# A change to a kernel

A Trainium2 kernel in Tile. Each change is traced through the code before it is run; then its result is given, and at the end why.

## The inputs

From the reference program:

~~~python
kernel_name = 'mk_xattn_ffn_d2_seqx_r8_8b9961'
~~~

The reference program's inputs, by name, type and shape:

~~~text
x: float32 [32, 64, 512]
ctx_4096: float32 [32, 64, 512]
mask_1x1xSxS2_ff0: float32 [1, 1, 64, 64]
L0_xattn_Wq_w: float32 [512, 512]
L0_xattn_Wq_b: float32 [512]
L0_xattn_Wk_w: float32 [512, 512]
L0_xattn_Wk_b: float32 [512]
L0_xattn_fn_w: float32 [512]
L0_xattn_qn_w: float32 [512]
L0_xattn_kn_w: float32 [512]
L0_ffn_c1_w: float32 [16, 512]
L0_ffn_c2_w: float32 [1792, 16]
L0_ffn_w1: float32 [1792, 512]
L0_ffn_w2t: float32 [1792, 512]
L1_xattn_Wq: float32 [4096, 512]
L1_xattn_Wk: float32 [1024, 512]
L1_xattn_Wv: float32 [1024, 512]
L1_xattn_Wo: float32 [512, 4096]
L1_xattn_q_norm_w: float32 [128]
L1_xattn_k_norm_w: float32 [128]
L1_ffn_weight: float32 [512, 512]
L1_ffn_bias: float32 [512]
L1_ffn_centroids: float32 [64, 512]
L1_ffn_assignments: int32 [512]
~~~

## The kernel

This version passes the check below. Parts that the changes do not touch are left out, as marked.

~~~python
from contextlib import ExitStack, contextmanager
import concourse.bass as bass
import concourse.tile as tile
from concourse import mybir
from concourse.masks import make_identity
from concourse._compat import with_exitstack
F32 = mybir.dt.float32
I32 = mybir.dt.int32
AF = mybir.ActivationFunctionType
ALU = mybir.AluOpType
AX = mybir.AxisListType
PSUM = bass.MemoryType.PSUM
P = 128
B = 32
S = 64
D = 512
C = D // P
NT = B * S // P
INTER = 1792
QW = 448
BLK = 32
NBQ = QW // BLK
HC = INTER // 2 // P
RANK = 16
G = 8
J = 4
HD = 128
NCL = 64
# ... lines 29 to 54 left out
):
    nc = tc.nc
    const = ctx.enter_context(tc.tile_pool(name="const", bufs=1))
    small = ctx.enter_context(tc.tile_pool(name="small", bufs=4))
    xpool = ctx.enter_context(tc.tile_pool(name="xpool", bufs=1))
    ident = const.tile([P, P], F32, name="ident")
    make_identity(nc, ident)
    ones = const.tile([P, 1], F32, name="ones")
    nc.vector.memset(ones, 1.0)
    eps5 = const.tile([P, 1], F32, name="eps5")
    nc.vector.memset(eps5, 1e-5)
    eps6 = const.tile([P, 1], F32, name="eps6")
    nc.vector.memset(eps6, 1e-6)
    down = const.tile([P, BLK], F32, name="down")
    nc.gpsimd.iota(
        down, pattern=[[-1, BLK]], base=BLK, channel_multiplier=0,
        allow_small_or_imprecise_dtypes=True,
    )
    XG = [xpool.tile([P, 4, D], F32, name=f"x_{i}", tag=f"x_{i}") for i in range(4)]
    X = [XG[t // 4][:, t % 4, :] for t in range(NT)]
    dram = ctx.enter_context(tc.tile_pool(name="dram", bufs=1, space=bass.MemoryType.DRAM))
    def ln_stats(mv, t):
        st = small.tile([P, 6], F32, name="st", tag="st")
        nc.vector.bn_stats(st, X[t])
        nc.vector.bn_aggr(mv, st)
    def ln_apply(xn, t, mean, rstd):
        nc.vector.tensor_scalar(xn, X[t], mean, rstd, ALU.subtract, ALU.mult)
    def layernorm(xn, t):
        mv = small.tile([P, 2], F32, name="mv", tag="mv")
        ln_stats(mv, t)
        rs = small.tile([P, 1], F32, name="rs", tag="rs")
        nc.scalar.activation(rs, mv[:, 1:2], AF.Sqrt, bias=eps5)
        nc.vector.reciprocal(rs, rs)
        ln_apply(xn, t, mv[:, 0:1], rs)
    def four_sums(eng, s, w11, w12, w21, w22, right, steps=(0, 1, 2, 3)):
        if right:
            pairs = ((w12, w11), (w22, s[0]), (w22, w12), (w21, s[1]))
        else:
            pairs = ((w21, w22), (s[0], w11), (w11, w21), (w12, s[1]))
        for k in steps:
            op = ALU.add if k == 0 and not right else ALU.subtract
            ins = eng.tensor_tensor(s[k], *pairs[k], op)
        return ins.ins
    ORDER = (1, 5, 6, 2, 7, 3, 4)
    UNUSED = {False: 2, True: 1}
    LEFT = {1: 0, 2: 1, 3: 7, 4: 3, 5: 4, 6: 5, 7: 6}
    RIGHT = {1: 0, 2: 2, 3: 3, 4: 7, 5: 4, 6: 5, 7: 6}
    def winograd(bank, mm, keep, put):
        b1 = bank()
        mm(1, b1, True)
        e1 = keep(0, b1)
        b2 = bank()
        mm(5, b2, True)
        e5 = keep(1, b2)
        mm(6, b1, False)
        u2 = keep(2, b1)
        b3 = bank()
        mm(2, b3, True)
        put(0, 0, b3, e1)
        mm(7, b1, False)
        put(1, 1, b1, e5)
        mm(3, b2, False)
        put(0, 1, b2, u2)
        mm(4, b1, False)
        put(1, 0, b1, None)
    def q_quarter(g, k):
        return wq1[g][:, 2 * (k % 2) : 2 * (k % 2) + 2, 256 * (k // 2) : 256 * (k // 2) + 256]
    def kv_quarter(p, k):
        return wkv1[2 * p + k % 2][:, 2 * (k // 2) : 2 * (k // 2) + 2, :]
    def o_quarter(g, k):
        return wo1[g][:, 2 * (k // 2) : 2 * (k // 2) + 2, 256 * (k % 2) : 256 * (k % 2) + 256]
    def kept(name, n):
        return [
            [dram.tile([P, 2, 256], F32, name=f"{name}_{g}_{k}", tag=f"{name}_{g}_{k}") for k in range(4)]
            for g in range(n)
        ]
    WQS, WKS, WOS = kept("wqs", G), kept("wks", G // 2), kept("wos", G)
    def transposed(ps, src):
        for c in range(C):
            nc.tensor.transpose(ps[:, c, :], src[:, c * P : (c + 1) * P], ident)
    with ExitStack() as l0:
        w1pool = l0.enter_context(tc.tile_pool(name="ffnw1", bufs=1, side="right"))
        C1R = w1pool.tile([P, C, 4, 32], F32, name="C1R")
        C2R = w1pool.tile([P, QW], F32, name="C2R")
        nc.vector.memset(C1R, 0.0)
        def place(n):
            return w1pool.tile([P, 2, QW], F32, name=n, tag=n)
        W1 = [[place(f"w1_{u}_{k}") for k in range(4)] for u in range(2)]
        for u in range(2):
            s = [place(f"w1s_{u}_{k}") for k in range(3)]
            W1[u] += [s[0], s[1], W1[u][UNUSED[True]], s[2]]
        prepool = l0.enter_context(tc.tile_pool(name="ffnprep", bufs=2, reuse_waits="tile"))
        W2S = [dram.tile([P, HC, 256], F32, name=f"w2s_{k}", tag=f"w2s_{k}") for k in range(4)]
        def prep(p, ps_t):
            xT = prepool.tile([P, C, 2 * P], F32, name=f"xT2_{p}", tag="xT2")
            for m in range(2):
                xn = prepool.tile([P, D], F32, name="xn2", tag="xn2")
                layernorm(xn, 2 * p + m)
                pt = ps_t.tile([P, C, P], F32, name="pt2", tag="pt")
                transposed(pt, xn)
                nc.scalar.copy(xT[:, :, m * P : (m + 1) * P], pt)
            pz = ps_t.tile([P, 2 * P], F32, name="pz", tag="pt")
            for c in range(C):
                nc.tensor.matmul(
                    pz, C1R[:, c].rearrange("p q r -> p (q r)"), xT[:, c, :],
                    start=c == 0, stop=c == C - 1,
                )
            z = prepool.tile([P, 2 * P], F32, name="z", tag="z", bufs=1)
            nc.scalar.copy(z, pz)
            return xT, z
        def sums(xT):
            q = [xT[:, 2 * k : 2 * k + 2, m * P : (m + 1) * P] for m in range(2) for k in range(2)]
            s = [prepool.tile([P, 2, P], F32, name=f"xs{k}", tag=f"xs{k}") for k in range(3)]
            q += [s[0], s[1], q[UNUSED[False]], s[2]]
            four_sums(nc.gpsimd, q[4:], *q[:4], False)
            return q
        with ExitStack() as pa:
            wpool = pa.enter_context(tc.tile_pool(name="l0w", bufs=1))
            wk = pa.enter_context(tc.tile_pool(name="l0work", bufs=2))
            ps_t = pa.enter_context(tc.tile_pool(name="ps_t", bufs=3, space=PSUM))
            ps_m = pa.enter_context(tc.tile_pool(name="ps_m", bufs=3, space=PSUM))
            ps_s = pa.enter_context(tc.tile_pool(name="ps_s", bufs=2, space=PSUM))
            WQ = wpool.tile([P, C, D], F32, name="WQ")
            WK = wpool.tile([P, C, D], F32, name="WK")
            bq = wpool.tile([P, D], F32, name="bq")
            bk = wpool.tile([P, D], F32, name="bk")
            fnb = wpool.tile([P, D], F32, name="fnb")
            colt = const.tile([P, 14], F32, name="colt")
            wqk = wpool.tile([P, C], F32, name="wqk")
            bmask = wpool.tile([P, P], F32, name="bmask")
# ... lines 185 to 187 left out
            def rows_of(i, ap):
                return ap[2 * i * P : (2 * i + 2) * P, :].rearrange("(a p) d -> p a d", p=P)
            def load_tokens(i):
                nc.sync.dma_start(XG[i // 2][:, 2 * (i % 2) : 2 * (i % 2) + 2, :], rows_of(i, x))
            def load_context(i):
                cn = wk.tile([P, 2, D], F32, name=f"cn_{i}", tag="cn", bufs=4)
                nc.sync.dma_start(cn, rows_of(i, cnat))
                return cn
            def load_turned(i):
                ct = wk.tile([P, C, 2 * P], F32, name=f"ct_{i}", tag="ct", bufs=2)
                nc.sync.dma_start(ct, cT[i // 2][:, :, 2 * P * (i % 2) : 2 * P * (i % 2 + 1)])
                return ct
            def norm_tokens(i, rs):
                mv = small.tile([P, 2, 2], F32, name="mv2", tag="mv2")
                for tt in range(2):
                    ln_stats(mv[:, tt, :], 2 * i + tt)
                nc.scalar.activation(rs, mv[:, :, 1], AF.Sqrt, bias=eps5)
                nc.vector.reciprocal(rs, rs)
                xn = wk.tile([P, 2, D], F32, name="xn", tag="xn")
                for tt in range(2):
                    ln_apply(xn[:, tt, :], 2 * i + tt, mv[:, tt, 0:1], rs[:, tt : tt + 1])
                return xn
            def norm_context(cn, rs):
                ss = small.tile([P, 2], F32, name="ss", tag="ss")
                for tt in range(2):
                    scr = wk.tile([P, D], F32, name="scr", tag="scr", bufs=1)
                    nc.scalar.activation(scr, cn[:, tt, :], AF.Square, accum_out=ss[:, tt : tt + 1])
                nc.scalar.activation(rs, ss, AF.Sqrt, bias=eps6, scale=1.0 / D)
                nc.vector.reciprocal(rs, rs)
            def norm(i, cn):
                rs = small.tile([P, 4], F32, name="rs4", tag="rs4")
                xn = norm_tokens(i, rs[:, 0:2])
                if i > 0:
                    norm_context(cn, rs[:, 2:4])
                return xn, rs
            def project(i, ct, xn, rs):
                kb = wk.tile([P, 2, D], F32, name=f"kb_{i}", tag="kb")
                qT = wk.tile([P, 2, C, P], F32, name=f"qT_{i}", tag="qT")
                sq = small.tile([P, 4], F32, name="sq4", tag="sq4")
                xT = wk.tile([P, 2, C, P], F32, name="xT", tag="xT")
                qb = wk.tile([P, 2, D], F32, name="qb", tag="qb", bufs=1)
                for tt in range(2):
                    pt = ps_t.tile([P, C, P], F32, name="pt", tag="pt")
# ... lines 231 to 235 left out
                for tt in range(2):
                    pk = ps_m.tile([P, D], F32, name="pk", tag="pm")
# ... lines 238 to 244 left out
                    scr = wk.tile([P, D], F32, name="scr", tag="scr", bufs=1)
                    nc.scalar.activation(scr, kb[:, tt, :], AF.Square, accum_out=sq[:, 2 + tt : 3 + tt])
                for tt in range(2):
                    pq = ps_m.tile([P, D], F32, name="pq", tag="pm")
# ... lines 249 to 251 left out
                    scr = wk.tile([P, D], F32, name="scr", tag="scr", bufs=1)
                    nc.scalar.activation(scr, qb[:, tt, :], AF.Square, accum_out=sq[:, tt : tt + 1])
                for tt in range(2):
                    pt = ps_t.tile([P, C, P], F32, name="ptq", tag="pt")
# ... lines 256 to 260 left out
            def attend0(i, cn, rs, kb, qT, sq):
                psc = ps_s.tile([P, 2, P], F32, name="psc", tag="psc")
                s1 = wk.tile([P, 2, P], F32, name="s1", tag="s1")
                for tt in range(2):
# ... lines 265 to 267 left out
                    pt = ps_t.tile([P, C, P], F32, name="ptk", tag="pt")
                    transposed(pt, kb[:, tt, :])
                    kT = wk.tile([P, C, P], F32, name="kT", tag="kT")
# ... lines 271 to 281 left out
                nm = small.tile([P, 2], F32, name="nm", tag="nm")
                nc.vector.tensor_reduce(nm, s1, AX.X, ALU.max, negate=True)
                sm = small.tile([P, 2], F32, name="sm", tag="sm")
# ... lines 285 to 290 left out
                pa_t = ps_t.tile([P, 2, P], F32, name="pa_t", tag="pt")
                for tt in range(2):
                    nc.tensor.transpose(pa_t[:, tt, :], s1[:, tt, :], ident)
                aT = wk.tile([P, 2, P], F32, name="aT", tag="aT")
                nc.scalar.copy(aT, pa_t)
                return (sm, aT), normed.ins
            def add_values(i, cn, sm, aT):
                for tt in range(2):
                    po = ps_m.tile([P, D], F32, name="po", tag="pm")
                    nc.tensor.matmul(po, aT[:, tt, :], cn[:, tt, :], start=True, stop=True)
                    xt = X[2 * i + tt]
                    nc.vector.scalar_tensor_tensor(xt, po, sm[:, tt : tt + 1], xt, ALU.mult, ALU.add)
            ct = {0: wk.tile([P, C, 2 * P], F32, name="ct_0", tag="ct", bufs=2)}
# ... lines 304 to 322 left out
            def started_behind(ins):
                n = len(nc.cur_bb.bb.instructions)
                yield
                for it in nc.cur_bb.bb.instructions[n:]:
                    if it.engine == mybir.EngineType.Pool:
                        tc.add_manual_dep(
                            it, ins.name,
                            mybir.DependencyInfo(mybir.DependencyClass.Sync, mybir.DependencyReason.DATA),
                        )
            def piece_of_w2(c):
                w = wpool.tile([P, 4, 256], F32, name=f"w2p_{c}", tag="w2p")
                s = wpool.tile([P, 3, 256], F32, name=f"w2t_{c}", tag="w2t")
                nc.sync.dma_start(w.rearrange("p (a b) d -> p a (b d)", a=2), w2[:, c : c + HC + 1 : HC, :])
                w = [w[:, k, :] for k in range(4)]
                s = [s[:, 0, :], s[:, 1, :], w[UNUSED[True]], s[:, 2, :]]
                def store():
                    for k in range(4):
                        nc.sync.dma_start(W2S[k][:, c, :], s[k])
                return lambda: four_sums(nc.gpsimd, s, *w, True), store
            NP = NT // 2
# ... lines 343 to 345 left out
            for i in range(NP + 2):
# ... lines 347 to 360 left out
                if 1 <= i < 5:
                    u, kk = (i - 1) // 2, (i - 1) % 2
                    for n in range(2):
                        nc.sync.dma_start(
                            W1[u][2 * kk + n],
                            w1[:, 2 * kk : 2 * kk + 2, (2 * u + n) * QW : (2 * u + n + 1) * QW],
# ... lines 367 to 380 left out
                if 1 <= i <= HC:
                    with started_behind(normed):
                        sum_up()
                        for n in range(*{3: (0, 2), 4: (2, 4), 5: (4, 6), 6: (6, 7), 7: (7, 8)}.get(i, (0, 0))):
                            w = W1[n // 4]
                            four_sums(nc.gpsimd, w[4:], *w[:4], True, (n % 4,))
            xT, z = prep(0, ps_t)
            xq = sums(xT)
        with ExitStack() as pb:
            wk = pb.enter_context(tc.tile_pool(name="ffnwork", bufs=2, reuse_waits="tile"))
            gpool = pb.enter_context(tc.tile_pool(name="ffng", bufs=1, reuse_waits="tile"))
            w2pool = pb.enter_context(
                tc.tile_pool(name="ffnw2", bufs=1, side="right", reuse_waits="tile")
            )
            ps_p = pb.enter_context(tc.tile_pool(name="ps_p", bufs=4, space=PSUM, reuse_waits="tile"))
            ps_t = pb.enter_context(tc.tile_pool(name="ps_t1", bufs=2, space=PSUM, reuse_waits="tile"))
            ps_i = pb.enter_context(tc.tile_pool(name="ps_i", bufs=1, space=PSUM, reuse_waits="tile"))
            W2 = [
                None if k == UNUSED[True] else w2pool.tile([P, HC, 256], F32, name=f"w2_{k}", tag=f"w2_{k}")
# ... lines 400 to 409 left out
            down_b = down[:, None, :].to_broadcast([P, 2 * NBQ, BLK])
            def chosen(z, u, m):
                pi = ps_i.tile([P, 2, 512], F32, name="pi", tag="pi")
                for n in range(2):
                    rows = slice(32 * (2 * u + n), 32 * (2 * u + n) + RANK)
                    with tc.high_priority(offset=100) if n == 1 else ExitStack():
                        nc.tensor.matmul(
                            pi[:, n, 0:QW], z[rows, m * P : (m + 1) * P], C2R[rows, :],
                            start=True, stop=True,
                        )
                pi = pi[:, :, 0:QW].rearrange("p n (a b) -> p n a b", b=BLK)
                mx = small.tile([P, 2, 2 * NBQ], F32, name="m", tag="m", bufs=2)
                nc.vector.tensor_reduce(mx[:, 0].rearrange("p (n a) -> p n a", n=2), pi, AX.X, ALU.max)
                e = wk.tile([P, 2 * NBQ, BLK], F32, name="e", tag="e", bufs=3)
                nc.vector.tensor_tensor(
                    e.rearrange("p (n a) b -> p n a b", n=2), pi,
                    mx[:, 0].rearrange("p (n a) -> p n a", n=2)[:, :, :, None].to_broadcast(
                        [P, 2, NBQ, BLK]
                    ),
                    ALU.is_equal,
                )
                nc.gpsimd.tensor_tensor(e, e, down_b, ALU.mult)
                nc.vector.tensor_reduce(mx[:, 1], e, AX.X, ALU.max)
                nc.vector.tensor_tensor(
                    e, e, mx[:, 1, :, None].to_broadcast([P, 2 * NBQ, BLK]), ALU.is_equal
                )
                return e.rearrange("p (n a) b -> p n (a b)", n=2)
            def front(xq, e, u):
                g = [gpool.tile([P, 2, QW], F32, name="g", tag="g", bufs=3) for m in range(2)]
                def mm(i, ps, first):
                    for c in range(2):
                        nc.tensor.matmul(
                            ps, xq[LEFT[i]][:, c, :], W1[u][RIGHT[i]][:, c, :],
                            start=first and c == 0, stop=c == 1, skip_group_check=True,
                        )
                def keep(n, ps):
                    h = wk.tile([P, QW], F32, name=f"hk{n}", tag="hk", bufs=3)
                    nc.scalar.copy(h, ps)
                    return h
                def put(m, n, ps, kept):
                    if (m, n) == (1, 1):
                        ps = keep(3, ps)
                    if kept is not None:
                        nc.vector.tensor_add(kept, ps, kept)
                        ps = kept
                    nc.vector.scalar_tensor_tensor(g[m][:, n, :], ps, 0.0, e[m][:, n], ALU.max, ALU.mult)
                winograd(lambda: ps_p.tile([P, QW], F32, name="ph", tag="pp"), mm, keep, put)
                return [t.rearrange("p n c -> p (n c)") for t in g]
            def turn(g, gq, u):
                for m in range(2):
                    gT = gpool.tile([P, HC, P], F32, name="gT", tag=f"gT{m}{u}")
                    for a, n in ((0, 4), (4, HC - 4)):
                        pt = ps_t.tile([P, n, P], F32, name="ptg", tag="pt")
                        for k in range(n):
                            nc.tensor.transpose(pt[:, k, :], g[m][:, (a + k) * P : (a + k + 1) * P], ident)
                        nc.scalar.copy(gT[:, a : a + n, :], pt)
                    gq[2 * m + u] = gT
            def back(p, gq, between=None):
                s = [gpool.tile([P, HC, P], F32, name=f"gs{k}", tag=f"gs{k}") for k in range(3)]
                q = gq + [s[0], s[1], gq[UNUSED[False]], s[2]]
                four_sums(nc.gpsimd, q[4:], *gq, False)
                def mm(i, ps, first):
                    for c in range(HC):
                        nc.tensor.matmul(
                            ps, q[LEFT[i]][:, c, :], W2[RIGHT[i]][:, c, :],
                            start=first and c == 0, stop=c == HC - 1, skip_group_check=True,
                        )
                    if i == ORDER[1] and between is not None:
                        between()
                def add(m, n, ps):
                    xq = X[2 * p + m][:, 256 * n : 256 * n + 256]
                    nc.vector.tensor_add(xq, xq, ps)
                def keep(n, ps):
                    add(*((0, 0), (1, 1), (0, 1))[n], ps)
                winograd(
                    lambda: ps_p.tile([P, 256], F32, name="po", tag="pp"), mm, keep,
                    lambda m, n, ps, kept: add(m, n, ps),
                )
            e = [chosen(z, 0, m) for m in range(2)]
            last = None
            for p in range(NP):
                if last is not None:
                    turn(last[1], last[0], 1)
                g = front(xq, e, 0)
                e = [chosen(z, 1, 0)]
                if last is None:
                    e.append(chosen(z, 1, 1))
                else:
                    back(p - 1, last[0], lambda: e.append(chosen(z, 1, 1)))
                if p + 1 < NP:
                    xT, z = prep(p + 1, ps_t)
                gq = [None] * 4
                turn(g, gq, 0)
                e_now = e
                if p + 1 < NP:
                    e = [chosen(z, 0, m) for m in range(2)]
                g = front(xq, e_now, 1)
                if p + 1 < NP:
                    xq = sums(xT)
                last = (gq, g)
            turn(last[1], last[0], 1)
            back(NP - 1, last[0])
    with ExitStack() as pc:
        wst = pc.enter_context(tc.tile_pool(name="l1w", bufs=1, side="right", reuse_waits="tile"))
        inputs = pc.enter_context(ExitStack())
        cpool = inputs.enter_context(tc.tile_pool(name="l1ctx", bufs=1, side="right", reuse_waits="tile"))
        wk = pc.enter_context(tc.tile_pool(name="l1work", bufs=2, reuse_waits="tile"))
        ps_j = pc.enter_context(tc.tile_pool(name="ps_j", bufs=3, space=PSUM, reuse_waits="tile"))
        ps_c = pc.enter_context(tc.tile_pool(name="ps_c", bufs=1, space=PSUM, reuse_waits="tile"))
        ps_v = pc.enter_context(tc.tile_pool(name="ps_v", bufs=1, space=PSUM, reuse_waits="tile"))
        ps_1 = pc.enter_context(tc.tile_pool(name="ps_1", bufs=2, space=PSUM, reuse_waits="tile"))
        msk = wk.tile([P, S], F32, name="msk", bufs=1)
# ... lines 522 to 524 left out
        wkc = wk.tile([P, 1], F32, name="wkc", bufs=1)
        nc.vector.tensor_mul(wkc, colt[:, 12:13], colt[:, 13:14])
        nc.vector.tensor_scalar(wkc, wkc, float(HD) ** -0.5, None, ALU.mult)
        ones32 = wk.tile([P, 32], F32, name="ones32", bufs=1)
        nc.vector.memset(ones32, 1.0)
        first_sums, context_sums, kv_products = [], [], []
        def load_weights(w_in, sums, n, T, right, tag, bufs):
            use = RIGHT if right else LEFT
            out = {
                i: wst.tile([P, 2, 256], F32, name=f"{tag}_{n}_{i}", tag=tag, bufs=bufs) for i in ORDER
# ... lines 535 to 548 left out
        def keep_sum(out, i, sums, n, right, last):
            k = (RIGHT if right else LEFT)[i] - 4
            if k >= 0:
                ins = nc.sync.dma_start(sums[n][k], out[i])
                tc.add_manual_dep(
                    ins.ins, last.ins.name,
                    mybir.DependencyInfo(mybir.DependencyClass.Sync, mybir.DependencyReason.DATA),
                    reason="stored after its use",
                )
        def bank():
            return ps_j.tile([P, 2, 256], F32, name="b", tag="pj")
        def products(out, lhs, rhs, first):
            for h in range(2):
                for c in range(2):
                    last = nc.tensor.matmul(
                        out[:, h, :], lhs(h, c), rhs(h, c),
                        start=first and h == 0 and c == 0, stop=c == 1, skip_group_check=True,
                    )
            return last
        def sbuf_keep(n, ps):
            e = wk.tile([P, 2, 256], F32, name=f"keep{n}", tag="keep", bufs=4)
            nc.scalar.copy(e, ps)
            return e
        def tokens(T):
            first = ExitStack() if T else tc.high_priority(offset=100)
            with first:
                return normed(T)
        def normed(T):
            xt = cpool.tile([P, C, 512], F32, name=f"xt_{T}", tag="xt")
            for a in range(4):
                xn = wk.tile([P, D], F32, name="xn1", tag="xn1")
                layernorm(xn, 4 * T + a)
                pt = ps_1.tile([P, C, P], F32, name="ptx", tag="p1")
# ... lines 582 to 585 left out
            s = [cpool.tile([P, 2, 256], F32, name=f"tx_{T}_{k}", tag=f"tx_{k}") for k in range(4)]
# ... lines 587 to 589 left out
        def context(T):
            ct = cpool.tile([P, C, 512], F32, name=f"ct_{T}", tag="ct")
            nc.sync.dma_start(ct, cT[T])
            v = ct.rearrange("p (h c) (t a k) -> p a h c t k", h=2, a=2, k=P)
            q = [v[:, a, h].rearrange("p c t k -> p t c k") for a in range(2) for h in range(2)]
            s = [cpool.tile([P, 2, 2, P], F32, name=f"sc_{T}_{k}", tag=f"sc_{k}") for k in range(4)]
            context_sums.append(four_sums(nc.gpsimd, s, *q, False))
            return q + s
        def project_kv(cts, gp, T):
            w = load_weights(kv_quarter, WKS, gp, T, True, "wkv", 6)
            kv = [wk.tile([P, 4, 2 * HD], F32, name=f"kv{k}", tag="kv", bufs=3) for k in range(2)]
            def mm(i, ps, first):
                last = products(ps, lambda h, c: cts[LEFT[i]][:, h, c, :], lambda h, c: w[i][:, c, :], first)
                kv_products.append(last.ins)
                if T == 0:
                    keep_sum(w, i, WKS, gp, True, last)
            def put(a, k, ps, kept):
                o = kv[k].rearrange("p (t a) c -> p a t c", a=2)[:, a]
                if kept is None:
                    nc.scalar.copy(o, ps)
                else:
                    nc.vector.tensor_add(o, ps, kept)
            winograd(bank, mm, sbuf_keep, put)
            return kv
        def project_q(xts, g, T):
            w = load_weights(q_quarter, WQS, g, T, False, "wq", 7)
            qT = wk.tile([P, 8, J, S], F32, name="qT1", tag="qT1", bufs=1)
            qsq = wk.tile([P, 8, J, S], F32, name="qsq", tag="qsq", bufs=1)
            def mm(i, ps, first):
                last = products(
                    ps, lambda h, c: w[i][:, c, h * HD : (h + 1) * HD],
                    lambda h, c: xts[RIGHT[i]][:, c, :], first,
                )
                if T == 0:
                    keep_sum(w, i, WQS, g, False, last)
            def quarter(t, hh, th):
                return t[:, 4 * th : 4 * th + 4, 2 * hh : 2 * hh + 2, :].rearrange("p b j t -> p j b t")
            def put(hh, th, ps, kept):
                o = quarter(qT, hh, th)
                ps = ps.rearrange("p j (b t) -> p j b t", t=S)
                if kept is None:
                    nc.scalar.copy(o, ps)
                else:
                    nc.vector.tensor_add(o, ps, kept.rearrange("p j (b t) -> p j b t", t=S))
                o = qT[:, 4 * th : 4 * th + 4, 2 * hh : 2 * hh + 2, :]
                nc.scalar.activation(
                    qsq[:, 4 * th : 4 * th + 4, 2 * hh : 2 * hh + 2, :], o, AF.Square
                )
            winograd(bank, mm, sbuf_keep, put)
            return qT, qsq
        def norms(kv, qsq):
            ksq = wk.tile([P, 4, HD], F32, name="ksq", tag="ksq", bufs=1)
            nc.scalar.activation(ksq, kv[:, :, 0:HD], AF.Square)
            ss = small.tile([P, 20], F32, name="ss20", tag="ss20")
            nc.vector.tensor_reduce(ss[:, 0:4], ksq, AX.X, ALU.add)
            pr = ps_1.tile([P, 512], F32, name="pr", tag="p1")
# ... lines 646 to 651 left out
            rt = wk.tile([P, 512], F32, name="rt", tag="rt", bufs=1)
            nc.scalar.activation(ss[:, 0:4], ss[:, 0:4], AF.Sqrt, bias=eps5, scale=1.0 / HD)
            nc.scalar.activation(rt, pr, AF.Sqrt, bias=eps5, scale=1.0 / HD)
            pt = ps_1.tile([P, 4, P], F32, name="prt", tag="p1")
# ... lines 656 to 663 left out
        def keys(kv, ss):
            kn = wk.tile([P, 4, HD], F32, name="kn", tag="ksq", bufs=1)
            nc.vector.tensor_mul(
                kn, kv[:, :, 0:HD], ss[:, 0:4, None].to_broadcast([P, 4, HD])
            )
            pt = ps_1.tile([P, 4, P], F32, name="ptk1", tag="p1")
            for a in range(4):
                nc.tensor.transpose(pt[:, a, :], kn[:, a, :], ident)
            kT = wk.tile([P, 512], F32, name="kT1", tag="kT1")
            nc.vector.tensor_scalar(kT, pt.rearrange("p a t -> p (a t)"), wkc, None, ALU.mult)
            return kT
        def softmax(h, qT, kT, ss):
            sc = ps_c.tile([P, 8, S], F32, name="sc", tag="sc")
# ... lines 677 to 685 left out
            pr = wk.tile([P, 8, S], F32, name="prob", tag="prob", bufs=3)
# ... lines 687 to 689 left out
            mx = small.tile([P, 2, 8], F32, name="mx", tag="mx")
# ... lines 691 to 695 left out
            def finish():
                nc.vector.tensor_reduce(mx[:, 1, :], pr, AX.X, ALU.add)
                nc.vector.reciprocal(mx[:, 1, :], mx[:, 1, :])
                nc.gpsimd.tensor_tensor(
                    pr, pr, mx[:, 1, :, None].to_broadcast([P, 8, S]), ALU.mult
                )
            return pr, finish
        def attend(oT, h, kv, pr):
            pt = ps_1.tile([P, 2, 2, P], F32, name="pta", tag="p1")
# ... lines 705 to 710 left out
            aT = wk.tile([P, 2, 2 * P], F32, name="aT1", tag="aT1", bufs=1)
            nc.scalar.copy(aT, pt.rearrange("p a b t -> p a (b t)"))
            pv = ps_v.tile([P, 2, 2, 2 * P], F32, name="pv", tag="pv")
# ... lines 714 to 723 left out
        def out_sums(oT):
            v = oT.rearrange("p (t a) (h c) k -> p a h t c k", a=2, h=2)
            q = [v[:, a, h] for a in range(2) for h in range(2)]
            s = [wk.tile([P, 2, 2, P], F32, name=f"so{k}", tag=f"so{k}", bufs=1) for k in range(4)]
            four_sums(nc.gpsimd, s, *q, False)
            return q + s
# ... lines 730 to 732 left out
            def mm(i, ps, first):
                last = products(ps, lambda h, c: ots[LEFT[i]][:, h, c, :], lambda h, c: w[i][:, c, :], first)
                if T == 0:
                    keep_sum(w, i, WOS, g, True, last)
            added = []
            def add(i, j, ps):
                added.append(nc.vector.tensor_add(xq[:, i, j], xq[:, i, j], ps).ins)
            def keep(n, ps):
                add(*((0, 0), (1, 1), (0, 1))[n], ps)
# ... lines 742 to 744 left out
        with tc.high_priority(offset=300):
# ... lines 746 to 751 left out
        last = None
        for n, (T, g) in enumerate(units):
# ... lines 754 to 760 left out
            oT = wk.tile([P, 4, J, P], F32, name="oT", tag="oT")
# ... lines 762 to 774 left out
        fpool = pc.enter_context(tc.tile_pool(name="l1ffn", bufs=1, side="right", reuse_waits="tile"))
        xT = [fpool.tile([P, C, P], F32, name=f"xT4_{t}") for t in range(NT)]
        WD = fpool.tile([P, C, D], F32, name="WD")
        CE = fpool.tile([P, C, NCL], F32, name="CE")
        bdb = wk.tile([P, D], F32, name="bdb", tag="rt", bufs=1)
        hits = fpool.tile([P, NCL], F32, name="hits")
        hit = fpool.tile([P, NT], F32, name="hit")
# ... lines 782 to 785 left out
        row = small.tile([NCL, 1], F32, name="row", tag="row", bufs=1)
# ... lines 787 to 789 left out
        asg_i = wk.tile([NCL, D], I32, name="asg_i", tag="prob", bufs=3)
        asg = wk.tile([NCL, D], F32, name="asg", tag="prob", bufs=3)
# ... lines 792 to 794 left out
        def clusters(t):
            xn = wk.tile([P, D], F32, name="xn1", tag="xn1")
            layernorm(xn, t)
            pt = ps_1.tile([P, C, P], F32, name="pt4", tag="p1")
            transposed(pt, xn)
            nc.scalar.copy(xT[t], pt)
            pl = ps_1.tile([P, NCL], F32, name="pl", tag="p1")
            for c in range(C):
                nc.tensor.matmul(pl, xT[t][:, c, :], CE[:, c, :], start=c == 0, stop=c == C - 1)
            nm = small.tile([P, 2], F32, name="nm4", tag="nm4")
            nc.vector.tensor_reduce(nm[:, 0:1], pl, AX.X, ALU.max)
            nc.vector.tensor_scalar(nm[:, 0:1], nm[:, 0:1], -10.0, None, ALU.mult)
            e = small.tile([P, NCL], F32, name="e4", tag="e4", bufs=2)
# ... lines 808 to 812 left out
        def dense(t):
            pd = ps_j.tile([P, D], F32, name="pd", tag="pj")
            for c in range(C):
                nc.tensor.matmul(pd, xT[t][:, c, :], WD[:, c, :], start=c == 0, stop=c == C - 1)
            y = wk.tile([P, D], F32, name="y", tag="keep", bufs=4)
            nc.vector.tensor_add(y, pd, bdb)
            nc.vector.scalar_tensor_tensor(y, y, hit[:, t : t + 1], X[t], ALU.mult, ALU.add)
            return y
        def choose(t, y):
            nc.vector.copy_predicated(X[t], rsel.bitcast(I32), y)
            nc.sync.dma_start(out[t * P : (t + 1) * P, :], X[t])
        EARLY = 4
# ... lines 825 to 830 left out
        pn = ps_1.tile([NCL, 1], F32, name="pn", tag="p1")
        nc.tensor.matmul(pn, hits, ones, start=True, stop=True)
        csel = small.tile([NCL, 1], F32, name="csel", tag="csel")
        nc.vector.tensor_scalar(csel, pn, 0.5, None, ALU.is_gt)
        cselb = small.tile([NCL, P], F32, name="cselb", tag="cselb", bufs=1)
        nc.vector.tensor_copy(cselb, csel.to_broadcast([NCL, P]))
        prs = ps_1.tile([P, D], F32, name="prs", tag="p1")
        nc.tensor.matmul(prs, cselb, asg, start=True, stop=True)
        rsel = wk.tile([P, D], F32, name="rsel", tag="ksq", bufs=1)
# ... lines 840 to 844 left out
def kernel(**inputs):
# ... lines 846 to 849 left out
    def rows(w):
        return w.T.reshape(-1, P, w.shape[0]).transpose(1, 0, 2)
    def by_chunk(v):
        return v.reshape(-1, P).T
# ... lines 854 to 889 left out
    for name, v in laid.items():
        v = np.ascontiguousarray(v)
        arrays[f"in_{name}"] = v
        args.append(
            nc.dram_tensor(f"in_{name}", v.shape, mybir.dt.from_np(v.dtype), kind="ExternalInput").ap()
        )
    args.append(nc.dram_tensor("out_0", (B * S, D), F32, kind="ExternalOutput").ap())
# ... lines 897 to 901 left out
~~~

## The check

Each version is built for the chip and then run in the instruction-level simulator with its race detector on. The run must end, and the outputs must be finite and agree with the reference within bounds. A version can fail by a data race, a semaphore race, a deadlock, NaN or inf, wrong values, a read of memory that it has not written, or a refusal by the build. The simulator fills memory that was never written with NaN and refuses most reads of bytes that still belong to an earlier tile. Tile gives a tile its slot at its first write; tiles of one tag take their slots in the order in which the code first writes them, while other ready work may be reordered; a deadlock over slots is found when the kernel is built.

## Change 1, to the kernel above

~~~diff
--- before.py
+++ after.py
@@ -6,6 +6,7 @@
 from concourse._compat import with_exitstack
 F32 = mybir.dt.float32
 I32 = mybir.dt.int32
+BF16 = mybir.dt.bfloat16
 AF = mybir.ActivationFunctionType
 ALU = mybir.AluOpType
 AX = mybir.AxisListType
@@ -70,6 +71,12 @@
         down, pattern=[[-1, BLK]], base=BLK, channel_multiplier=0,
         allow_small_or_imprecise_dtypes=True,
     )
+    downcol = const.tile([P, 1], F32, name="downcol")
+    for q in range(4):
+        nc.gpsimd.iota(
+            downcol[32 * q : 32 * q + 32, :], pattern=[[0, 1]], base=BLK, channel_multiplier=-1,
+            allow_small_or_imprecise_dtypes=True,
+        )
     XG = [xpool.tile([P, 4, D], F32, name=f"x_{i}", tag=f"x_{i}") for i in range(4)]
     X = [XG[t // 4][:, t % 4, :] for t in range(NT)]
     dram = ctx.enter_context(tc.tile_pool(name="dram", bufs=1, space=bass.MemoryType.DRAM))
@@ -137,18 +144,15 @@
         C1R = w1pool.tile([P, C, 4, 32], F32, name="C1R")
         C2R = w1pool.tile([P, QW], F32, name="C2R")
         nc.vector.memset(C1R, 0.0)
-        def place(n):
-            return w1pool.tile([P, 2, QW], F32, name=n, tag=n)
-        W1 = [[place(f"w1_{u}_{k}") for k in range(4)] for u in range(2)]
-        for u in range(2):
-            s = [place(f"w1s_{u}_{k}") for k in range(3)]
-            W1[u] += [s[0], s[1], W1[u][UNUSED[True]], s[2]]
+        W1 = [w1pool.tile([P, 2, 2 * QW], F32, name=f"w1_{k}", tag=f"w1_{k}") for k in range(4)]
+        w1s = [w1pool.tile([P, 2, 2 * QW], F32, name=f"w1s_{k}", tag=f"w1s_{k}") for k in range(3)]
+        W1 += [w1s[0], w1s[1], W1[UNUSED[False]], w1s[2]]
         prepool = l0.enter_context(tc.tile_pool(name="ffnprep", bufs=2, reuse_waits="tile"))
         W2S = [dram.tile([P, HC, 256], F32, name=f"w2s_{k}", tag=f"w2s_{k}") for k in range(4)]
         def prep(p, ps_t):
             xT = prepool.tile([P, C, 2 * P], F32, name=f"xT2_{p}", tag="xT2")
             for m in range(2):
-                xn = prepool.tile([P, D], F32, name="xn2", tag="xn2")
+                xn = prepool.tile([P, D], F32, name="xn2", tag="xn2", bufs=1)
                 layernorm(xn, 2 * p + m)
                 pt = ps_t.tile([P, C, P], F32, name="pt2", tag="pt")
                 transposed(pt, xn)
@@ -163,11 +167,37 @@
             nc.scalar.copy(z, pz)
             return xT, z
         def sums(xT):
-            q = [xT[:, 2 * k : 2 * k + 2, m * P : (m + 1) * P] for m in range(2) for k in range(2)]
+            q = [xT[:, 2 * k : 2 * k + 2, m * P : (m + 1) * P] for k in range(2) for m in range(2)]
             s = [prepool.tile([P, 2, P], F32, name=f"xs{k}", tag=f"xs{k}") for k in range(3)]
-            q += [s[0], s[1], q[UNUSED[False]], s[2]]
-            four_sums(nc.gpsimd, q[4:], *q[:4], False)
+            q += [s[0], s[1], q[UNUSED[True]], s[2]]
+            four_sums(nc.gpsimd, q[4:], *q[:4], True)
             return q
+        CHOICE = [dram.tile([4 * NBQ, 2 * P], BF16, name=f"choice_{p}", tag=f"choice_{p}") for p in range(NT // 2)]
+        def first_largest(pi, e, choice, n):
+            w, k = n * QW, n * NBQ
+            mx = small.tile([P, k], F32, name=f"m{n}", tag=f"m{n}", bufs=2)
+            e4 = e.rearrange("p (n a b) -> p n a b", n=n, b=BLK)
+            pi = pi.rearrange("p n (a b) -> p n a b", b=BLK)
+            mx3 = mx.rearrange("p (n a) -> p n a", n=n)
+            nc.vector.tensor_reduce(mx3, pi, AX.X, ALU.max)
+            nc.vector.tensor_tensor(
+                e4, pi, mx3[:, :, :, None].to_broadcast([P, n, NBQ, BLK]), ALU.is_equal
+            )
+            e3 = e.rearrange("p (a b) -> p a b", b=BLK)
+            nc.gpsimd.tensor_tensor(e3, e3, down[:, None, :].to_broadcast([P, k, BLK]), ALU.mult)
+            nc.vector.tensor_reduce(choice, e3, AX.X, ALU.max)
+        def key_product(out, z, m, q):
+            rows = slice(32 * q, 32 * q + RANK)
+            nc.tensor.matmul(out, z[rows, m * P : (m + 1) * P], C2R[rows, :], start=True, stop=True)
+        def keep_choice(p, choices, ps_t):
+            pt = ps_t.tile([4 * NBQ, 2 * P], F32, name="ptc", tag="pt")
+            for m in range(2):
+                nc.tensor.transpose(pt[:, m * P : (m + 1) * P], choices[m], ident)
+            ct = prepool.tile([4 * NBQ, 2 * P], BF16, name="choiceT", tag="choiceT", bufs=1)
+            nc.scalar.copy(ct, pt)
+            nc.sync.dma_start(CHOICE[p], ct)
+        def new_choices():
+            return [prepool.tile([P, 4 * NBQ], F32, name="choice", tag="choice", bufs=2) for _ in range(2)]
         with ExitStack() as pa:
             wpool = pa.enter_context(tc.tile_pool(name="l0w", bufs=1))
             wk = pa.enter_context(tc.tile_pool(name="l0work", bufs=2))
@@ -359,11 +389,12 @@
                         nc.sync.dma_start(C1R[:, :, q, 0:RANK], c1)
                         nc.sync.dma_start(C2R[32 * q : 32 * q + RANK, :], c2[:, q * QW : (q + 1) * QW])
                 if 1 <= i < 5:
-                    u, kk = (i - 1) // 2, (i - 1) % 2
-                    for n in range(2):
+                    cols_v = slice(QW * ((i - 1) // 2), QW * ((i - 1) // 2) + QW)
+                    for k in (2, 3) if i % 2 else (0, 1):
+                        h = 2 * QW * (k // 2)
                         nc.sync.dma_start(
-                            W1[u][2 * kk + n],
-                            w1[:, 2 * kk : 2 * kk + 2, (2 * u + n) * QW : (2 * u + n + 1) * QW],
+                            W1[k][:, :, cols_v],
+                            w1[:, 2 * (k % 2) : 2 * (k % 2) + 2, h + cols_v.start : h + cols_v.stop],
                         )
                 now = ready
                 if 0 < i < NP - 1:
@@ -382,18 +413,30 @@
                     with started_behind(normed):
                         sum_up()
                         for n in range(*{3: (0, 2), 4: (2, 4), 5: (4, 6), 6: (6, 7), 7: (7, 8)}.get(i, (0, 0))):
-                            w = W1[n // 4]
-                            four_sums(nc.gpsimd, w[4:], *w[:4], True, (n % 4,))
-            xT, z = prep(0, ps_t)
-            xq = sums(xT)
+                            w = [t[:, :, QW * (n // 4) : QW * (n // 4) + QW] for t in W1]
+                            four_sums(nc.gpsimd, w[4:], *w[:4], False, (n % 4,))
+                if i == 4:
+                    xT, z = prep(0, ps_t)
+                    choices = new_choices()
+                if 5 <= i <= NP:
+                    for q in range(2 * (i - 5), 2 * (i - 5) + 2):
+                        pi = ps_m.tile([P, 1, D], F32, name="pi0", tag="pm")[:, :, 0:QW]
+                        key_product(pi[:, 0], z, q // 4, q % 4)
+                        e = prepool.tile([P, D], F32, name="e0", tag="xn2", bufs=1)[:, 0:QW]
+                        first_largest(pi, e, choices[q // 4][:, NBQ * (q % 4) : NBQ * (q % 4) + NBQ], 1)
+                if i == NP:
+                    keep_choice(0, choices, ps_t)
+                    xq = sums(xT)
+            xT, z = prep(1, ps_t)
+        PARTS = ((0, 3), (3, HC - 3))
         with ExitStack() as pb:
             wk = pb.enter_context(tc.tile_pool(name="ffnwork", bufs=2, reuse_waits="tile"))
             gpool = pb.enter_context(tc.tile_pool(name="ffng", bufs=1, reuse_waits="tile"))
             w2pool = pb.enter_context(
                 tc.tile_pool(name="ffnw2", bufs=1, side="right", reuse_waits="tile")
             )
-            ps_p = pb.enter_context(tc.tile_pool(name="ps_p", bufs=4, space=PSUM, reuse_waits="tile"))
-            ps_t = pb.enter_context(tc.tile_pool(name="ps_t1", bufs=2, space=PSUM, reuse_waits="tile"))
+            ps_p = pb.enter_context(tc.tile_pool(name="ps_p", bufs=3, space=PSUM, reuse_waits="tile"))
+            ps_t = pb.enter_context(tc.tile_pool(name="ps_t1", bufs=1, space=PSUM, reuse_waits="tile"))
             ps_i = pb.enter_context(tc.tile_pool(name="ps_i", bufs=1, space=PSUM, reuse_waits="tile"))
             W2 = [
                 None if k == UNUSED[True] else w2pool.tile([P, HC, 256], F32, name=f"w2_{k}", tag=f"w2_{k}")
@@ -407,75 +450,75 @@
                     if k < 4
                     else W2S[k - 4],
                 )
-            down_b = down[:, None, :].to_broadcast([P, 2 * NBQ, BLK])
-            def chosen(z, u, m):
-                pi = ps_i.tile([P, 2, 512], F32, name="pi", tag="pi")
-                for n in range(2):
-                    rows = slice(32 * (2 * u + n), 32 * (2 * u + n) + RANK)
-                    with tc.high_priority(offset=100) if n == 1 else ExitStack():
-                        nc.tensor.matmul(
-                            pi[:, n, 0:QW], z[rows, m * P : (m + 1) * P], C2R[rows, :],
-                            start=True, stop=True,
+            def spread_choice(p, u):
+                c0, n = PARTS[u]
+                t = wk.tile([P, 2, n, 2 * P], BF16, name=f"ch{u}_{p}", tag=f"ch{u}", bufs=1)
+                d = CHOICE[p].rearrange("(i j b) t -> b i j t", i=2, b=4)
+                for b in range(4):
+                    for i in range(2):
+                        nc.sync.dma_start(
+                            t[32 * b : 32 * b + 32, i],
+                            d[b : b + 1, i, c0 : c0 + n].to_broadcast([32, n, 2 * P]),
                         )
-                pi = pi[:, :, 0:QW].rearrange("p n (a b) -> p n a b", b=BLK)
-                mx = small.tile([P, 2, 2 * NBQ], F32, name="m", tag="m", bufs=2)
-                nc.vector.tensor_reduce(mx[:, 0].rearrange("p (n a) -> p n a", n=2), pi, AX.X, ALU.max)
-                e = wk.tile([P, 2 * NBQ, BLK], F32, name="e", tag="e", bufs=3)
-                nc.vector.tensor_tensor(
-                    e.rearrange("p (n a) b -> p n a b", n=2), pi,
-                    mx[:, 0].rearrange("p (n a) -> p n a", n=2)[:, :, :, None].to_broadcast(
-                        [P, 2, NBQ, BLK]
-                    ),
-                    ALU.is_equal,
-                )
-                nc.gpsimd.tensor_tensor(e, e, down_b, ALU.mult)
-                nc.vector.tensor_reduce(mx[:, 1], e, AX.X, ALU.max)
-                nc.vector.tensor_tensor(
-                    e, e, mx[:, 1, :, None].to_broadcast([P, 2 * NBQ, BLK]), ALU.is_equal
-                )
-                return e.rearrange("p (n a) b -> p n (a b)", n=2)
-            def front(xq, e, u):
-                g = [gpool.tile([P, 2, QW], F32, name="g", tag="g", bufs=3) for m in range(2)]
+                return t
+            def chosen(z, m, choice):
+                pi = ps_i.tile([P, 4, 512], F32, name="pi", tag="pi")
+                for q in range(4):
+                    with tc.high_priority(offset=100) if q else ExitStack():
+                        key_product(pi[:, q, 0:QW], z, m, q)
+                for v in range(2):
+                    first_largest(
+                        pi[:, 2 * v : 2 * v + 2, 0:QW],
+                        wk.tile([P, 2 * QW], F32, name="e", tag="e"),
+                        choice[:, 2 * NBQ * v : 2 * NBQ * v + 2 * NBQ], 2,
+                    )
+            def front(xq, gq, ch, u):
+                c0, n = PARTS[u]
+                def bank():
+                    return ps_p.tile([P, n, P], F32, name="ph", tag="pp")
                 def mm(i, ps, first):
-                    for c in range(2):
-                        nc.tensor.matmul(
-                            ps, xq[LEFT[i]][:, c, :], W1[u][RIGHT[i]][:, c, :],
-                            start=first and c == 0, stop=c == 1, skip_group_check=True,
-                        )
-                def keep(n, ps):
-                    h = wk.tile([P, QW], F32, name=f"hk{n}", tag="hk", bufs=3)
+                    for c in range(n):
+                        for d in range(2):
+                            nc.tensor.matmul(
+                                ps[:, c, :], W1[LEFT[i]][:, d, (c0 + c) * P : (c0 + c + 1) * P],
+                                xq[RIGHT[i]][:, d, :],
+                                start=first and c == 0 and d == 0, stop=d == 1, skip_group_check=True,
+                            )
+                def keep(k, ps):
+                    h = wk.tile([P, n, P], F32, name=f"hk{k}", tag="hk", bufs=3)
                     nc.scalar.copy(h, ps)
                     return h
-                def put(m, n, ps, kept):
-                    if (m, n) == (1, 1):
+                def put(i, m, ps, kept):
+                    if (i, m) == (1, 1):
                         ps = keep(3, ps)
                     if kept is not None:
-                        nc.vector.tensor_add(kept, ps, kept)
-                        ps = kept
-                    nc.vector.scalar_tensor_tensor(g[m][:, n, :], ps, 0.0, e[m][:, n], ALU.max, ALU.mult)
-                winograd(lambda: ps_p.tile([P, QW], F32, name="ph", tag="pp"), mm, keep, put)
-                return [t.rearrange("p n c -> p (n c)") for t in g]
-            def turn(g, gq, u):
-                for m in range(2):
-                    gT = gpool.tile([P, HC, P], F32, name="gT", tag=f"gT{m}{u}")
-                    for a, n in ((0, 4), (4, HC - 4)):
-                        pt = ps_t.tile([P, n, P], F32, name="ptg", tag="pt")
-                        for k in range(n):
-                            nc.tensor.transpose(pt[:, k, :], g[m][:, (a + k) * P : (a + k + 1) * P], ident)
-                        nc.scalar.copy(gT[:, a : a + n, :], pt)
-                    gq[2 * m + u] = gT
-            def back(p, gq, between=None):
-                s = [gpool.tile([P, HC, P], F32, name=f"gs{k}", tag=f"gs{k}") for k in range(3)]
-                q = gq + [s[0], s[1], gq[UNUSED[False]], s[2]]
-                four_sums(nc.gpsimd, q[4:], *gq, False)
+                        nc.vector.tensor_add(ps, ps, kept)
+                    g = gq[2 * m + i][u]
+                    nc.vector.scalar_tensor_tensor(
+                        g, ch[:, i, :, m * P : (m + 1) * P], downcol, ps, ALU.is_equal, ALU.mult
+                    )
+                    nc.scalar.activation(g, g, AF.Relu)
+                winograd(bank, mm, keep, put)
+            def out_sums(gq):
+                s = [
+                    [gpool.tile([P, n, P], F32, name=f"gs{k}", tag=f"gs{k}{u}") for u, (_, n) in enumerate(PARTS)]
+                    for k in range(3)
+                ]
+                s = [s[0], s[1], gq[UNUSED[False]], s[2]]
+                for u in range(2):
+                    four_sums(nc.gpsimd, [t[u] for t in s], *(t[u] for t in gq), False)
+                return s
+            def back(p, gq, between):
+                def chunk(q, c):
+                    u = int(c >= PARTS[1][0])
+                    return q[u][:, c - PARTS[u][0], :]
                 def mm(i, ps, first):
                     for c in range(HC):
                         nc.tensor.matmul(
-                            ps, q[LEFT[i]][:, c, :], W2[RIGHT[i]][:, c, :],
+                            ps, chunk(gq[LEFT[i]], c), W2[RIGHT[i]][:, c, :],
                             start=first and c == 0, stop=c == HC - 1, skip_group_check=True,
                         )
-                    if i == ORDER[1] and between is not None:
-                        between()
+                    between(i)
                 def add(m, n, ps):
                     xq = X[2 * p + m][:, 256 * n : 256 * n + 256]
                     nc.vector.tensor_add(xq, xq, ps)
@@ -485,30 +528,40 @@
                     lambda: ps_p.tile([P, 256], F32, name="po", tag="pp"), mm, keep,
                     lambda m, n, ps, kept: add(m, n, ps),
                 )
-            e = [chosen(z, 0, m) for m in range(2)]
+            ch = {(0, u): spread_choice(0, u) for u in range(2)}
             last = None
             for p in range(NP):
+                more = p + 1 < NP
+                gq = [
+                    [
+                        gpool.tile([P, n, P], F32, name="gT", tag=f"gT{m}{i}{u}", bufs=2 - u)
+                        for u, (_, n) in enumerate(PARTS)
+                    ]
+                    for m in range(2) for i in range(2)
+                ]
+                front(xq, gq, ch.pop((p, 0)), 0)
+                if more:
+                    if p:
+                        xT, z = prep(p + 1, ps_t)
+                    choices = new_choices()
+                    chosen(z, 0, choices[0])
+                def between(i):
+                    if i == ORDER[1]:
+                        chosen(z, 1, choices[1])
+                    if i == ORDER[4]:
+                        keep_choice(p + 1, choices, ps_t)
+                        ch[p + 1, 0] = spread_choice(p + 1, 0)
                 if last is not None:
-                    turn(last[1], last[0], 1)
-                g = front(xq, e, 0)
-                e = [chosen(z, 1, 0)]
-                if last is None:
-                    e.append(chosen(z, 1, 1))
+                    back(p - 1, last, between if more else lambda i: None)
                 else:
-                    back(p - 1, last[0], lambda: e.append(chosen(z, 1, 1)))
-                if p + 1 < NP:
-                    xT, z = prep(p + 1, ps_t)
-                gq = [None] * 4
-                turn(g, gq, 0)
-                e_now = e
-                if p + 1 < NP:
-                    e = [chosen(z, 0, m) for m in range(2)]
-                g = front(xq, e_now, 1)
-                if p + 1 < NP:
+                    between(ORDER[1])
+                    between(ORDER[4])
+                front(xq, gq, ch.pop((p, 1)), 1)
+                if more:
+                    ch[p + 1, 1] = spread_choice(p + 1, 1)
                     xq = sums(xT)
-                last = (gq, g)
-            turn(last[1], last[0], 1)
-            back(NP - 1, last[0])
+                last = gq + out_sums(gq)
+            back(NP - 1, last, lambda i: None)
     with ExitStack() as pc:
         wst = pc.enter_context(tc.tile_pool(name="l1w", bufs=1, side="right", reuse_waits="tile"))
         inputs = pc.enter_context(ExitStack())
~~~

### Trace

1. The diff, in order.
   - A `BF16` name is added, and `downcol` ([P,1], `const`) is filled by four Pool iotas.
   - `W1` becomes four [P,2,896] tiles plus three sums, with the left operand's unused slot. `xn2` drops to one buffer.
   - `sums` uses right-operand order.
   - New: `CHOICE` (eight DRAM bf16 [56,256] tiles), `first_largest`, `key_product`, `keep_choice`, `new_choices`.
   - The W1 loads and sum slices change. `prep(0)` moves to i == 4, its choices to i = 5..8, and `prep(1)` goes after the loop.
   - PSUM in the second phase: `ps_p` 3, `ps_t1` 1, `ps_i` one tile of four banks.
   - `spread_choice`, `chosen`, `front`, `out_sums` and `back` are new or rewritten, `turn` is gone, and the p loop is reordered.

2. `downcol`. Each iota writes partitions 32q..32q+31 with `base=BLK, channel_multiplier=-1`, so all 128 partitions are written. With the channel counted from the operand's first partition the value is 32 − p%32, matching `down`, which is 32 − b. If the channel were absolute, q = 1 would give 0 and below. The four separate calls only make sense for the relative count; the Trainium skill does not say which holds. This stays a small residual risk.

3. W1 loads. w1 has 1792 = 2·896 columns. i=1: k=2,3, columns 896..1343 into v0. i=2: k=0,1, columns 0..447. i=3: k=2,3, columns 1344..1791 into v1. i=4: k=0,1, columns 448..895. All eight blocks are written, with row pair `k % 2` and column half `k // 2`. Read as a left matrix (hidden × D), index 2·half + contraction is A11, A12, A21, A22.

4. W1 sums. n = 0,1 runs at i=3. Its reads are W1[2], W1[3], W1[0] in v0, loaded by i=2. n = 2,3 runs at i=4. n = 4,5 at i=5 uses v1, complete at i=4; n=6 and n=7 follow. Step 2 with `right=False` is w11 − w21 into `W1[UNUSED[False]]` = W1[2], in place over A21. Could a later step still need A21? Step 3 is w12 − s1 and LEFT never names 2, so the overwrite is harmless.

5. `sums(xT)`. The list is k outer, m inner, so index 2k+m is B11, B12, B21, B22. Step 2 writes w22 − w12 over q[1]; RIGHT never names 1, and step 3 reads w21 and s[1]. `pz` reads xT inside `prep`, earlier in code than `sums`, so the in-place write is ordered after it.

6. First-phase timing. `prep(0)` at i=4 reads X[0] and X[1]; the calls to `add_values` lie in left-out lines, but NP+2 = 10 trips for 8 pairs put pair 0 about two trips behind, near i=2. The guard of the `C1R`/`C2R` loads is left out, so its trip number cannot be checked. They precede `if 1 <= i < 5` in the body, so any trip up to 4 suffices. Choices: i=5 q 0,1; i=6 q 2,3; i=7 q 4,5; i=8 q 6,7. `q // 4` selects the token half and `q % 4` the quarter. All 56 columns of both tiles are filled before `keep_choice(0, ...)` at i=8. `z` (one buffer) is replaced only by `prep(1)` after the loop.

7. `first_largest`. n=1: pi is [P,1,448], seen as [P,1,14,32]; mx is [P,14]; e is 448 wide. n=2: pi is two banks' [P,2,448], e is 896 wide, choice gets 28 columns. Pool touches only `e3` and `down`, both SBUF. `pi` is read by Vector only, one PSUM input per instruction. The result is 32 − b of the first maximum, 1..32, exact in bf16.

8. Different row tiles write through `key_product` (rows 32q). Could two hit one bank? `pi[:, q, 0:QW]` has pitch 512 fp32 = 2 KiB, so each q has its own bank; `pi0` is a separate tile per q. The row-tile collision does not arise.

9. PSUM count: 3 + 1 + 4 = 8 banks in the second phase; 3+3+2 = 8 in the first. `ptc` [56,256] fp32 is 1 KiB.

10. DRAM path. Rows of CHOICE are block 14q+a = hidden/32. "(i j b) t" with i=2, b=4 gives j=7, and block = 28i + 4j + b. Hidden half i is 28 blocks, a chunk four blocks, and b sits on partitions 32b..32b+31. Destination [32,n,256] equals the broadcast source; a DMA source may repeat. The DMA writing `CHOICE[p]` comes earlier in code than the eight reads of each `spread_choice` call, and DRAM tiles are tracked as `W2S` is. `ct` is a bf16 SBUF write by Scalar, so the PSUM write-dtype rule is not touched.

11. `front` accumulation. `start=first and c == 0 and d == 0`: one start per bank, then c=1 d=0 lacks it. The skill's PSUM page says the first flag clears bits for the whole bank, so those columns overwrite and d=1 adds. n=4 fills 512 columns exactly; n=3 uses 384.

12. `put` now runs `tensor_add(ps, ps, kept)` into PSUM. Is a modified bank accumulated on later? (0,0) alters b3, never used again. (1,1) first copies b1 through `keep(3, ps)`, so b1 survives for product 4. (0,1) alters b2 after product 3, its last. (1,0) adds nothing. The fp32 write is legal, and the next owner begins with start. `hk` has three slots: the fourth copy takes e1's, whose last read is put(0,0), earlier.

13. The mask: (ch == downcol)·ps, then Relu. ps is PSUM or SBUF and ch is SBUF; both start at partition 0. Relu after a 0/1 factor equals the old relu·mask. g is [hidden, n, tokens] at `gq[2*m+i][u]`, directly the stationary operand `back` wants, so removing `turn` loses nothing.

14. `back`: chunk c 0..2 comes from part 0, 3..6 from part 1. `last` = gq + [s0, s1, gq[2], s3] has eight entries for LEFT up to 7. Step 2 of `four_sums` overwrites gq[2][u] after step 0 read it.

15. Slots over the loop.
   - p=0: front(0,0), chosen on z(1), keep_choice(1), spread(1,0) after ch0's last read, front(0,1), spread(1,1), sums on xT(1).
   - p=1: front(1,0) takes the second gT..0 buffer while `last` holds the first; prep(2) reuses xT2_0, whose readers ended in front(0,1); back(0) frees gT..1 before front(1,1).
   - p=7: `more` is false, ch (7,0) and (7,1) exist from p=6, and a final back(7) follows.
   - `ptc` and `pt2` share one slot, each freed by a Scalar copy that needs no later tile.

   No cycle appears.

16. Space. `ffnprep`: −2048 + 448 + 512 = −1088. `ffnwork`: 16128 to 7168+6144+3072+4096 = 20480, +4352. `ffng`: 35840 to 12288+8192+10752 = 31232, −4608. Net −1344 bytes; w1 stays 50176, and `downcol` and the `m1`/`m2` tags are tiny. The total falls.

17. Forecast. No certain fault was found. The riskiest new access is the broadcast read of `CHOICE[p]` in `spread_choice`, closed by `nc.sync.dma_start(CHOICE[p], ct)` ahead of it with all 56 rows filled. What remains open is the iota's channel origin and the unseen trip of the C1R/C2R loads. A pass is expected.

Verdict before the run: it passes the check (chance of passing: 78 in 100).

### Result

The version passed the check.

## Why change 1 passed

A near version deadlocked:

~~~text
DeadlockException: Deadlock detected!
Tile po_1993 (needed by I-1994, InstMatmult from kernel.py::507) is waiting for a slot of tag 'pp' of pool 'ps_p' (bufs=3); all of that tag's slots are held by ph_1851, ph_1862, ph_1883.
Tile gT_1847 (needed by I-1893, InstTensorScalarPtr from kernel.py::496) is waiting for a slot of tag 'gT00' of pool 'ffng' (bufs=1); all of that tag's slots are held by gT_1634.
Tile gT_1849 (needed by I-1917, InstTensorScalarPtr from kernel.py::496) is waiting for a slot of tag 'gT10' of pool 'ffng' (bufs=1); all of that tag's slots are held by gT_1636.
[cut]
~~~

From that version to this one (the hunks that bear on the fault; 7 others are left out):

~~~diff
--- before.py
+++ after.py
@@ -493,5 +494,5 @@
                     if kept is not None:
                         nc.vector.tensor_add(ps, ps, kept)
-                    g = gq[2 * m + i][:, c0 : c0 + n, :]
+                    g = gq[2 * m + i][u]
                     nc.vector.scalar_tensor_tensor(
                         g, ch[:, i, :, m * P : (m + 1) * P], downcol, ps, ALU.is_equal, ALU.mult
@@ -499,12 +500,21 @@
                     nc.scalar.activation(g, g, AF.Relu)
                 winograd(bank, mm, keep, put)
+            def out_sums(gq):
+                s = [
+                    [gpool.tile([P, n, P], F32, name=f"gs{k}", tag=f"gs{k}{u}") for u, (_, n) in enumerate(PARTS)]
+                    for k in range(3)
+                ]
+                s = [s[0], s[1], gq[UNUSED[False]], s[2]]
+                for u in range(2):
+                    four_sums(nc.gpsimd, [t[u] for t in s], *(t[u] for t in gq), False)
+                return s
             def back(p, gq, between):
-                s = [gpool.tile([P, HC, P], F32, name=f"gs{k}", tag=f"gs{k}") for k in range(3)]
-                q = gq + [s[0], s[1], gq[UNUSED[False]], s[2]]
-                four_sums(nc.gpsimd, q[4:], *gq, False)
+                def chunk(q, c):
+                    u = int(c >= PARTS[1][0])
+                    return q[u][:, c - PARTS[u][0], :]
                 def mm(i, ps, first):
                     for c in range(HC):
                         nc.tensor.matmul(
-                            ps, q[LEFT[i]][:, c, :], W2[RIGHT[i]][:, c, :],
+                            ps, chunk(gq[LEFT[i]], c), W2[RIGHT[i]][:, c, :],
                             start=first and c == 0, stop=c == HC - 1, skip_group_check=True,
                         )
@@ -524,5 +534,9 @@
                 more = p + 1 < NP
                 gq = [
-                    gpool.tile([P, HC, P], F32, name="gT", tag=f"gT{m}{i}") for m in range(2) for i in range(2)
+                    [
+                        gpool.tile([P, n, P], F32, name="gT", tag=f"gT{m}{i}{u}", bufs=2 - u)
+                        for u, (_, n) in enumerate(PARTS)
+                    ]
+                    for m in range(2) for i in range(2)
                 ]
                 front(xq, gq, ch.pop((p, 0)), 0)
~~~

The easiest place to break is the crossing of `front` and `back` over the slots of `pp` and `gT`. In trip p ≥ 1, `front(xq, gq, ch.pop((p, 0)), 0)` comes before `back(p - 1, ...)`, which still reads the previous `gT` tiles. One `winograd` call in `front` takes three `ph` tiles, all of `ps_p` (`bufs=3`), and they are released only as `put` writes into `gT`.

The near version had one whole `gT{m}{i}` tile per tag and one slot. Its message shows the cycle: `po_1993`, which `back` needs, waits for `pp`, held by `ph_1851`, `ph_1862` and `ph_1883`; `gT_1847` and `gT_1849` wait for `gT_1634` and `gT_1636`. That `back` is what must release those older tiles follows from the code.

Here `tag=f"gT{m}{i}{u}", bufs=2 - u` gives part 0 a second slot, so the early `front` finishes its `put` calls and returns its banks. Part 1 keeps one slot, but its `front` comes after `back(p - 1, ...)`. `g = gq[2 * m + i][u]` and `chunk` make the parts separate tiles. The deciding rule, from the message and the code, is that a tile waits for a free slot of its tag, so tiles that hold all of a tag's slots may not depend on a later user that itself waits for a slot of that tag.

On a chip. No chip run of this version is shown, and a pass in the simulator leaves that open.

The trace in hindsight. The forecast was right. Step 15 decided it: "front(1,0) takes the second gT..0 buffer while `last` holds the first", and `back(0)` frees part 1 before `front(1,1)`. It did not follow the `pp` slots, three of three held inside one `front`, which is the other half of the cycle, and step 17 named the `CHOICE[p]` read as riskiest instead.

The net of −1344 bytes and the eight banks recount correctly. Step 2 left the iota's channel origin open; counting from the operand's start partition settles it, and the pass agrees. Step 6 estimated pair 0's `add_values` trip and left the `C1R`/`C2R` guard open, both on left-out lines; the pass shows they were in time for this run.

To carry over. When a producer for the next trip is moved ahead of the consumer of the last one, follow both pools: while the producer holds slots that the consumer needs (here all three `pp` banks), the output slot it needs (`gT`) must not wait on that later consumer. A second output slot is needed only for the part written before the consumer.
